# Reordering the vector, scalar and tensor engine streams around the attention-to-MLP handover, the third MLP stage and the down projection

A Trainium2 kernel in raw Bass, reviewed for correctness before it was run.

## The reference

~~~python
import numpy as np
import jax
import jax.numpy as jnp
def _softmax(x, axis=-1):
    return jax.nn.softmax(x, axis=axis)
def _gelu(x):
    return jax.nn.gelu(x, approximate=True)
def _silu(x):
    return jax.nn.silu(x)
def _sigmoid(x):
    return jax.nn.sigmoid(x)
def _layernorm(x, axis=-1, eps=1e-05):
    m = jnp.mean(x, axis=axis, keepdims=True)
    v = jnp.var(x, axis=axis, keepdims=True)
    return (x - m) / jnp.sqrt(v + eps)
def _scatter_add(tgt, idx, src, axis=0):
    return tgt.at[idx].add(src)
def _segment_sum(src, seg, n):
    return jax.ops.segment_sum(src, seg, n)
kernel_name = 'mk_sandwich_d1_jaxref_r8_2f93e9'
def setup_inputs(seed: int=0):
    np.random.seed(seed)
    _w = jnp.asarray
    def _L0_attn_setup():
        import math
        import jax, jax.numpy as jnp
        import numpy as np
        N_HEAD = 16
        key = jax.random.key(seed)
        k1, k2, k3, k4 = jax.random.split(key, 4)
        B, T, C, R = (4, 256, 128, 64)
        std = 0.02
        return {'hidden_states': jax.random.normal(k1, (B, T, C), dtype=jnp.float32), 'W_basis': jax.random.normal(k2, (R, C), dtype=jnp.float32) * std, 'W_v': jax.random.normal(k3, (C, C), dtype=jnp.float32) * std, 'b_v': jnp.zeros((C,), dtype=jnp.float32), 'W_o': jax.random.normal(k4, (C, C), dtype=jnp.float32) * std, 'b_o': jnp.zeros((C,), dtype=jnp.float32)}
    _L0_attn_in = _L0_attn_setup()
    def _L0_ffn_setup():
        import jax, jax.numpy as jnp
        import numpy as np
        D_IN, D_HID = (128, 512)
        def _ternary(key, shape):
            return jax.random.randint(key, shape, -1, 2).astype(jnp.float32)
        def _tlin(x, w, s):
            return jnp.einsum('bsi,oi->bso', x, w) * s
        key = jax.random.key(seed)
        ks = jax.random.split(key, 12)
        inv = lambda fan: 1.0 / np.sqrt(fan).astype(np.float32)
        return {'x': jax.random.normal(ks[0], (4, 256, D_IN), dtype=jnp.float32), 'w1_w': _ternary(ks[1], (D_HID, D_IN)), 'w1_s': jax.random.uniform(ks[2], (D_HID,), dtype=jnp.float32) * inv(D_IN), 'w2_w': _ternary(ks[3], (D_HID, D_IN)), 'w2_s': jax.random.uniform(ks[4], (D_HID,), dtype=jnp.float32) * inv(D_IN), 'h1_w': _ternary(ks[5], (D_HID, D_HID)), 'h1_s': jax.random.uniform(ks[6], (D_HID,), dtype=jnp.float32) * inv(D_HID), 'h2_w': _ternary(ks[7], (D_HID, D_HID)), 'h2_s': jax.random.uniform(ks[8], (D_HID,), dtype=jnp.float32) * inv(D_HID), 'w3_w': _ternary(ks[9], (D_IN, D_HID)), 'w3_s': jax.random.uniform(ks[10], (D_IN,), dtype=jnp.float32) * inv(D_HID)}
    _L0_ffn_in = _L0_ffn_setup()
    _d = {'L0_attn_hidden_states': _L0_attn_in['hidden_states'], 'L0_attn_W_basis': _L0_attn_in['W_basis'], 'L0_attn_W_v': _L0_attn_in['W_v'], 'L0_attn_b_v': _L0_attn_in['b_v'], 'L0_attn_W_o': _L0_attn_in['W_o'], 'L0_attn_b_o': _L0_attn_in['b_o'], 'L0_ffn_w1_w': _L0_ffn_in['w1_w'], 'L0_ffn_w1_s': _L0_ffn_in['w1_s'], 'L0_ffn_w2_w': _L0_ffn_in['w2_w'], 'L0_ffn_w2_s': _L0_ffn_in['w2_s'], 'L0_ffn_h1_w': _L0_ffn_in['h1_w'], 'L0_ffn_h1_s': _L0_ffn_in['h1_s'], 'L0_ffn_h2_w': _L0_ffn_in['h2_w'], 'L0_ffn_h2_s': _L0_ffn_in['h2_s'], 'L0_ffn_w3_w': _L0_ffn_in['w3_w'], 'L0_ffn_w3_s': _L0_ffn_in['w3_s']}
    _x0 = _d['L0_attn_hidden_states']
    _d['L0_attn_hidden_states'] = jax.random.normal(jax.random.fold_in(jax.random.key(seed), 1), (8, 1024, 128), dtype=_x0.dtype)
    del _x0
    return _d
def reference(L0_attn_hidden_states, L0_attn_W_basis, L0_attn_W_v, L0_attn_b_v, L0_attn_W_o, L0_attn_b_o, L0_ffn_w1_w, L0_ffn_w1_s, L0_ffn_w2_w, L0_ffn_w2_s, L0_ffn_h1_w, L0_ffn_h1_s, L0_ffn_h2_w, L0_ffn_h2_s, L0_ffn_w3_w, L0_ffn_w3_s):
    def _L0_attn_ref(hidden_states, W_basis, W_v, b_v, W_o, b_o):
        import math
        import jax, jax.numpy as jnp
        import numpy as np
        N_HEAD = 16
        B, T, C = hidden_states.shape
        nh = N_HEAD
        hd = C // nh
        R = W_basis.shape[0]
        latent = hidden_states @ W_basis.T
        v = hidden_states @ W_v.T + b_v
        v = v.reshape(B, T, nh, hd).transpose(0, 2, 1, 3)
        scores = jnp.einsum('bqr,bkr->bqk', latent, latent) * (1.0 / math.sqrt(R))
        causal = jnp.tril(jnp.ones((T, T), dtype=bool))
        scores = jnp.where(causal[None, :, :], scores, -jnp.inf)
        att = jax.nn.softmax(scores, axis=-1)
        y = jnp.einsum('bqk,bhkd->bhqd', att, v)
        y = y.transpose(0, 2, 1, 3).reshape(B, T, C)
        out = y @ W_o.T + b_o
        return out
    def _L0_ffn_ref(x, w1_w, w1_s, w2_w, w2_s, h1_w, h1_s, h2_w, h2_s, w3_w, w3_s):
        import jax, jax.numpy as jnp
        import numpy as np
        D_IN, D_HID = (128, 512)
        def _ternary(key, shape):
            return jax.random.randint(key, shape, -1, 2).astype(jnp.float32)
        def _tlin(x, w, s):
            return jnp.einsum('bsi,oi->bso', x, w) * s
        h = jax.nn.silu(_tlin(x, w1_w, w1_s)) * _tlin(x, w2_w, w2_s)
        h = jax.nn.gelu(_tlin(h, h1_w, h1_s), approximate=False)
        h = jax.nn.gelu(_tlin(h, h2_w, h2_s), approximate=False)
        return _tlin(h, w3_w, w3_s)
    x = L0_attn_hidden_states
    x = x + _layernorm(_L0_attn_ref(_layernorm(x, axis=-1), L0_attn_W_basis, L0_attn_W_v, L0_attn_b_v, L0_attn_W_o, L0_attn_b_o), axis=-1)
    x = x + _layernorm(_L0_ffn_ref(_layernorm(x, axis=-1), L0_ffn_w1_w, L0_ffn_w1_s, L0_ffn_w2_w, L0_ffn_w2_s, L0_ffn_h1_w, L0_ffn_h1_s, L0_ffn_h2_w, L0_ffn_h2_s, L0_ffn_w3_w, L0_ffn_w3_s), axis=-1)
    return x
_drawn_inputs = setup_inputs
def setup_inputs(seed=0):
    import zlib
    import numpy as np
    out = dict(_drawn_inputs(seed))
    spreads = {'L0_attn_b_v': (0.0, 0.1), 'L0_attn_b_o': (0.0, 0.1)}
    factors = {}
    for name, (base, spread) in spreads.items():
        noise = np.random.default_rng([zlib.crc32(name.encode()), seed]).standard_normal(out[name].shape)
        drawn = base * np.exp(spread * noise) if base else spread * noise
        out[name] = jnp.asarray(drawn.astype(out[name].dtype))
    for name, factor in factors.items():
        out[name] = (out[name] * factor).astype(out[name].dtype)
    return out
~~~

## The kernel before

This version passed the check below.

Parts that the change does not touch are left out, as marked.

~~~python
from contextlib import ExitStack
import concourse.bass as bass
from concourse import mybir
F32 = mybir.dt.float32
F32R = mybir.dt.float32r
BF16 = mybir.dt.bfloat16
I32 = mybir.dt.int32
U32 = mybir.dt.uint32
ALU = mybir.AluOpType
ACT = mybir.ActivationFunctionType
AX_X = mybir.AxisListType.X
P = 128
BANK = 512
EPS = 1e-5
NEG = -3.0e38
def layer_kernel(nc, x, w_basis_dup_t, w_v, w_o_t, b_v, b_o, w_mlp_t, s_mlp, s_down, out):
    T = x.shape[1]
    B = x.shape[0]
    C = x.shape[2]
    R = w_basis_dup_t.shape[1] // 2
    HID = w_mlp_t.shape[1]
    KC = HID // P
    NT = T // P
    HALVES = T // BANK
    G = B * T // BANK
    GT = BANK // P
    SCALE = float(R) ** -0.5
    assert C == P and 2 * R == P and HALVES == 2 and B % 2 == 0
    chunks = [(j, q, min(BANK, T - q)) for j in range(NT) for q in range(j * P, T, BANK)]
    NCH = len(chunks)
# ... lines 31 to 35 left out
    NMX = len(max_chunks)
    W1, W2, WH1, WH2, W3 = 0, 1, 2, 2 + KC, 2 + 2 * KC
    WK = W3 + 1
    W_STEP = 3
    w_late = range(W_STEP * (B // 2 - 1), WK)
    assert w_mlp_t.shape[0] == WK * P and KC * C == HID
    with ExitStack() as ctx:
        def sb(name, shape, dt=F32, scope=ctx):
            return scope.enter_context(nc.sbuf_tensor(name, shape, dt))
        def sem(name):
            return ctx.enter_context(nc.semaphore(name))
# ... lines 47 to 72 left out
        o_ln = sb("o_ln", [P, NT, C])
        xn2 = sb("xn2", [P, GT, C])
        xt_hi = sb("xt_hi", [P, 1, BANK], F32R)
        xt_lo = sb("xt_lo", [P, 1, BANK], F32R)
# ... lines 77 to 95 left out
        with ExitStack() as two:
# ... lines 97 to 103 left out
            h3_full = sb("h3_full", [P, 2, BANK], F32, two)
            h3_hi = sb("h3_hi", [P, KC, BANK], F32R, two)
            h3_lo = sb("h3_lo", [P, KC, BANK], F32R, two)
            yt = sb("yt", [P, BANK], F32, two)
            y_ln = sb("y_ln", [P, GT, C], F32, two)
        with ExitStack() as one:
            ps = lambda name, shape: one.enter_context(nc.psum_tensor(name, shape, F32))
# ... lines 111 to 114 left out
        with ExitStack() as two:
            ps = lambda name, shape: two.enter_context(nc.psum_tensor(name, shape, F32))
            ps_t = ps("ps_t", [P, GT, P])
            ps_y = ps("ps_y", [P, GT, P])
            ps_g = ps("ps_g", [P, 2, BANK])
            ps_u = ps("ps_u", [P, 2, BANK])
# ... lines 121 to 161 left out
        both_var = sem("both_var")
        both_ready = sem("both_ready")
        xn2_ready = sem("xn2_ready")
        t2_done = sem("t2_done")
# ... lines 166 to 179 left out
        h3_hi_ready = sem("h3_hi_ready")
        h3_ready = sem("h3_ready")
        y_done = sem("y_done")
        yt_ready = sem("yt_ready")
        y_back = sem("y_back")
# ... lines 185 to 193 left out
        def aggregate(v, steps, stats, mean, var, d, eps):
            n = C // 2
            v.tensor_tensor(mean, stats[:, :, 1], stats[:, :, 4], ALU.add)
            steps.then(v.tensor_tensor(d, stats[:, :, 1], stats[:, :, 4], ALU.subtract))
            v.tensor_scalar(mean, mean, 0.5, None, ALU.mult)
            v.scalar_tensor_tensor(out=var, in0=stats[:, :, 2], scalar=2 * n * eps,
                                   in1=stats[:, :, 5], op0=ALU.add, op1=ALU.add)
# ... lines 201 to 203 left out
        AGGREGATE_STEPS = 2
        x_cols, y_cols = slice(0, GT), slice(GT, 2 * GT)
        LN1_STEPS = 2 + AGGREGATE_STEPS
        POST_STEPS = 1 + AGGREGATE_STEPS + 1
        BOTH_STEPS = 1 + AGGREGATE_STEPS
        block = ctx.enter_context(nc.Block())
        @block.sync
        def _(sp):
# ... lines 212 to 224 left out
            sp.dma_start(s_down_col[:], s_down).then_inc(s_loaded, 16)
            outr = out.rearrange("b (h t p) c -> (b h) p t c", p=P, t=GT)
            with sp.Fori(0, G) as g:
                sp.wait_ge(out_ready, g + 1)
                sp.dma_start(outr[bass.ds(g, 1)].rearrange("g p t c -> (g p) t c"),
                             x_sb[:, bass.ts(g, GT), :]).then_inc(out_stored, 16)
            sp.wait_ge(out_stored, 16 * G)
        @block.gpsimd
        def _(pool):
# ... lines 234 to 262 left out
            def add_x1(b):
                pool.wait_ge(o_ln_ready, b + 1)
                xs = x_sb[:, bass.ts(b, NT), :]
                pool.tensor_tensor(xs, xs, o_ln[:], ALU.add).then_inc(x1_ready, 1)
            def rstd_both(n, cols=slice(None)):
                pool.wait_ge(both_var, n + 1)
                pool.tensor_tensor(ln_rstd[:, cols], ln_var[:, cols], minus_half[:, cols],
                                   ALU.pow).then_inc(both_ready, 1)
            def lo_weights(k):
                pool.wait_ge(w_hi_ready, k + 1)
# ... lines 273 to 294 left out
            def add_y(g):
                pool.wait_ge(y_ln_ready, g + 1)
                xs = x_sb[:, bass.ts(g, GT), :]
                pool.tensor_tensor(xs, xs, y_ln[:], ALU.add).then_inc(out_ready, 1)
            rstd_both(1, x_cols)
# ... lines 300 to 305 left out
            for g in range(G - 2, G + 2):
                rstd_both(g + 1, y_cols)
                add_y(g - 2)
        @block.scalar
        def _(act):
# ... lines 311 to 344 left out
            def round_xt(g):
                act.wait_ge(t2_done, g + 1)
                act.copy(xt_hi[:, 0, :], ps_t[:].rearrange("p t c -> p (t c)")).then_inc(xt2_hi_ready, 1)
            def step(b, p, prep=True, norm=True, weights=()):
                if prep:
                    copy_xt(b + 1)
# ... lines 351 to 354 left out
                exp(b, 2)
                if not prep:
                    round_xt(0)
                copy_o(b, p, 0)
# ... lines 359 to 361 left out
                copy_o(b, p, 2)
                for k in weights:
                    hi_weights(k)
                copy_o(b, p, 3)
# ... lines 366 to 382 left out
            with act.Fori(0, B // 2 - 1) as i:
                step(2 * i, 0, weights=[W_STEP * i, W_STEP * i + 1])
                step(2 * i + 1, 1, weights=[W_STEP * i + 2])
            step(B - 2, 0, norm=False, weights=w_late)
            step(B - 1, 1, prep=False, norm=False)
            def silu(g, c):
                act.wait_ge(g_done, KC * g + c + 1)
                act.activation(gate[:, c % 2, :], ps_g[:, c % 2, :], ACT.Silu,
                               scale=scales[:, 0, c:c + 1]).then_inc(gate_ready, 1)
            def hi_h1(g, c):
                act.wait_ge(gated, KC * g + c + 1)
                act.copy(h1_hi[:, c, :], h1_full[:, c, :]).then_inc(h1_hi_ready, 1)
            def gelu2(g, c):
                act.wait_ge(h2_done, KC * g + c + 1)
                if c >= 2:
                    act.wait_ge(h2_ready, KC * g + c - 1)
                act.activation(h2_full[:, c % 2, :], ps_h[:, c % 2, :], ACT.Gelu,
                               scale=scales[:, 2, c:c + 1]).then_inc(h2_act, 1)
            def hi_h2(g, c):
                act.wait_ge(h2_act, KC * g + c + 1)
                act.copy(h2_hi[:, c, :], h2_full[:, c % 2, :]).then_inc(h2_hi_ready, 1)
            def gelu3(g, c):
                act.wait_ge(h3_done, KC * g + c + 1)
                if c >= 2:
                    act.wait_ge(h3_ready, KC * g + c - 1)
                act.activation(h3_full[:, c % 2, :], ps_h[:, c % 2, :], ACT.Gelu,
                               scale=scales[:, 3, c:c + 1]).then_inc(h3_act, 1)
            def hi_h3(g, c):
                act.wait_ge(h3_act, KC * g + c + 1)
                act.copy(h3_hi[:, c, :], h3_full[:, c % 2, :]).then_inc(h3_hi_ready, 1)
            def scale_y(g):
                act.wait_ge(y_done, g + 1)
                act.activation(yt[:], ps_y[:].rearrange("p t n -> p (t n)"), ACT.Copy,
                               scale=s_down_col[:, 0:1]).then_inc(yt_ready, 1)
            def mlp_step(g, has_t=True, has_3=True, has_y=True, last_o=False):
                silu(g, 0)
                silu(g, 1)
                if last_o:
                    copy_o(B - 1, 1, NT - 3)
                if has_3:
                    hi_h2(g - 1, KC - 1)
                if has_y:
                    scale_y(g - 2)
                hi_h1(g, 0)
                silu(g, 2)
                hi_h1(g, 1)
                silu(g, 3)
                hi_h1(g, 2)
                if last_o:
                    copy_o(B - 1, 1, NT - 2)
                if has_3:
                    gelu3(g - 1, 0)
                hi_h1(g, 3)
                if last_o:
                    copy_o(B - 1, 1, NT - 1)
                if has_3:
                    hi_h3(g - 1, 0)
                if has_t:
                    round_xt(g + 1)
                if has_3:
                    for c in range(1, KC):
                        gelu3(g - 1, c)
                        hi_h3(g - 1, c)
                for c in range(KC):
                    gelu2(g, c)
                    if c < KC - 1:
                        hi_h2(g, c)
            act.wait_ge(s_loaded, 32)
            mlp_step(0, has_3=False, has_y=False, last_o=True)
            mlp_step(1, has_y=False)
            with act.Fori(2, G - 1) as g:
                mlp_step(g)
            mlp_step(G - 1, has_t=False)
            hi_h2(G - 1, KC - 1)
            scale_y(G - 2)
            for c in range(KC):
                gelu3(G - 1, c)
                hi_h3(G - 1, c)
            scale_y(G - 1)
        @block.vector
        def _(v):
            def setup():
                v.wait_ge(w_attn_loaded, 80)
                v.tensor_copy(b_v_bc[:], b_v_col[:].to_broadcast([P, P])).then_inc(setup_dve, 1)
                v.wait_ge(setup_pe, 1)
                v.tensor_copy(w_vo[:], ps_prep[:, 0, 0:P]).then_inc(setup_dve, 1)
                v.wait_ge(setup_pe, 2)
                v.tensor_tensor(b_vo_bc[:], ps_prep[:, 1, 0:P], b_o_bc[:], ALU.add).then_inc(setup_dve, 1)
            half_tiles = [list(range(NT // 2)), list(range(NT // 2, NT))]
            def ln1_stats(b, half):
                if half == 0:
                    v.wait_ge(x_loaded, 16 * (b + 1))
                for t in half_tiles[half]:
                    ins = v.bn_stats(bn[:, t, :], x_sb[:, bass.ds(b * NT + t, 1), :])
                ins.then_inc(ln1_step, 1)
            def ln1_variance(b):
                v.wait_ge(ln1_step, LN1_STEPS * b + 2)
                aggregate(v, Steps(v, ln1_step, LN1_STEPS * b + 2), bn[:], ln_mean[:], ln_var[:],
                          ln_t[:], EPS).then_inc(ln1_var, 1)
            def ln1_scale(b):
                v.wait_ge(ln1_rstd, b + 1)
                v.scalar_tensor_tensor(out=ln_bias[:], in0=ln_mean[:], scalar=-1.0, in1=ln_rstd[:],
                                       op0=ALU.mult, op1=ALU.mult).then_inc(ln1_ready, 1)
            def lo_lat(b, p):
                for h in range(HALVES):
                    s = slice(h * BANK, (h + 1) * BANK)
                    v.wait_ge(hi_ready, HALVES * b + h + 1)
                    v.tensor_copy(lat_hl[p][0:R, s], lat_hh[p][0:R, s])
                    v.tensor_tensor(lat_hl[p][R:P, s], ps_prep[R:P, h, :],
                                    lat_hh[p][R:P, s].bitcast(F32), ALU.subtract)
                    v.tensor_tensor(lat_l1[p][0:R, s], ps_prep[0:R, h, :],
                                    lat_hh[p][0:R, s].bitcast(F32), ALU.subtract).then_inc(lo_ready, 1)
            def bias_values(b, p):
                for h in range(HALVES):
                    v.wait_ge(val_done, HALVES * b + h + 1)
                    n = BANK // P
                    v.tensor_tensor(values[p][:, h * n:(h + 1) * n, 0:C],
                                    ps_prep[:, h, :].rearrange("p (t c) -> p t c", c=C),
                                    b_vo_bc[:].unsqueeze(1).to_broadcast([P, n, C]),
                                    ALU.add).then_inc(val_ready, 1)
            def take_max(b, n):
                t, k, width = max_chunks[n]
                v.wait_ge(max_scores_done, NMX * b + n + 1)
                v.reduce_max(row_max[:, k // BANK, t:t + 1], ps_max[:, n % 2, 0:width],
                             AX_X).then_inc(max_ready, 1)
            def join_max(b):
                v.wait_ge(max_ready, NMX * (b + 1))
                two = slice(BANK // P, NT)
                v.tensor_tensor(row_max[:, 0, two], row_max[:, 0, two], row_max[:, 1, two],
                                ALU.max).then_inc(max_joined, 1)
            def post_stats(b, p, tiles):
                for t in tiles:
                    v.wait_ge(o_ready, NT * b + t + 1)
                    ins = v.bn_stats(post_bn[:, t, :], o_sb[p][:, t, 0:C])
                return ins
            def post_variance(b, p, ins):
                st = Steps(v, post_step, POST_STEPS * b)
                st.then(ins)
                r = o_sb[p][:, :, C]
                v.scalar_tensor_tensor(out=post_r2[:], in0=r, scalar=EPS, in1=r,
                                       op0=ALU.mult, op1=ALU.mult)
                st.then(aggregate(v, st, post_bn[:], post_mean[:], post_v[:], post_t[:], 0.0))
                v.tensor_tensor(post_v[:], post_v[:], post_r2[:], ALU.add).then_inc(post_var, 1)
            def post_normalise(b, p, tiles):
                for t in tiles:
                    ins = v.tensor_scalar(o_ln[:, t, :], o_sb[p][:, t, 0:C], post_mean[:, t:t + 1],
                                          post_rstd[:, t:t + 1], ALU.subtract, ALU.mult)
                if tiles[-1] == NT - 1:
                    ins.then_inc(o_ln_ready, 1)
            def prep_step(b, p, last=False):
                lo_lat(b + 1, 1 - p)
                take_max(b + 1, 0)
                take_max(b + 1, 1)
                if not last:
                    ln1_stats(b + 2, 0)
                bias_values(b + 1, 1 - p)
                take_max(b + 1, 2)
                if last:
                    both_variance(0, (x1_stats(0, 0), x1_stats(1, GT))[1])
                else:
                    ln1_stats(b + 2, 1)
                take_max(b + 1, 3)
                if not last:
                    ln1_variance(b + 2)
                take_max(b + 1, 4)
                post_stats(b, p, range(0, 2))
                if last:
                    v.wait_ge(both_ready, 1)
                    normalise_x1(0, 0)
                else:
                    ln1_scale(b + 2)
                post_stats(b, p, range(2, 4))
                for n in range(5, 8):
                    take_max(b + 1, n)
                post_stats(b, p, [4])
                take_max(b + 1, 8)
                post_stats(b, p, [5])
                for n in range(9, NMX):
                    take_max(b + 1, n)
                join_max(b + 1)
                if last:
                    v.wait_ge(w_lo_ready, WK)
                    v.tensor_reduce(lo_max[:], w_lo[:].rearrange("p k n -> p (k n)").bitcast(U32),
                                    AX_X, ALU.max).then_inc(flag_step, 1)
                post_variance(b, p, post_stats(b, p, [6, 7]))
                if last:
                    v.wait_ge(flag_step, 2)
                    v.tensor_scalar(lo_flag[:], ps_prep[0:1, 1, 0:1], 0.0, None,
                                    ALU.is_gt).then_inc(flag_step, 1)
                v.wait_ge(post_ready, b + 1)
                post_normalise(b, p, range(NT))
            def x1_stats(g, first):
                for t in range(GT):
                    ins = v.bn_stats(bn[:, first + t, :], x_sb[:, bass.ds(g * GT + t, 1), :])
                return ins
            def both_variance(n, ins, cols=slice(None)):
                st = Steps(v, both_step, BOTH_STEPS * n)
                st.then(ins)
                aggregate(v, st, bn[:, cols], ln_mean[:, cols], ln_var[:, cols], ln_t[:, cols],
                          EPS).then_inc(both_var, 1)
            def normalise_x1(g, first=0):
                for t in range(GT):
                    a = first + t
                    ins = v.tensor_scalar(xn2[:, t, :], x_sb[:, bass.ds(g * GT + t, 1), :],
                                          ln_mean[:, a:a + 1], ln_rstd[:, a:a + 1],
                                          ALU.subtract, ALU.mult)
                ins.then_inc(xn2_ready, 1)
            def lo_xt(g):
                v.wait_ge(xt2_hi_ready, g + 1)
                v.tensor_tensor(xt_lo[:, 0, :], ps_t[:].rearrange("p t c -> p (t c)"),
                                xt_hi[:, 0, :].bitcast(F32), ALU.subtract).then_inc(xt2_ready, 1)
            def gate_h1(g, c):
                v.wait_ge(gate_ready, KC * g + c + 1)
                v.wait_ge(u_done, KC * g + c + 1)
                v.scalar_tensor_tensor(out=h1_full[:, c, :], in0=ps_u[:, c % 2, :],
                                       scalar=scales[:, 1, c:c + 1], in1=gate[:, c % 2, :],
                                       op0=ALU.mult, op1=ALU.mult).then_inc(gated, 1)
            def lo_h1(g, c):
                v.wait_ge(h1_hi_ready, KC * g + c + 1)
                v.tensor_tensor(h1_lo[:, c, :], h1_full[:, c, :], h1_hi[:, c, :].bitcast(F32),
                                ALU.subtract).then_inc(h1_ready, 1)
            def lo_h2(g, c):
                v.wait_ge(h2_hi_ready, KC * g + c + 1)
                v.tensor_tensor(h2_lo[:, c, :], h2_full[:, c % 2, :], h2_hi[:, c, :].bitcast(F32),
                                ALU.subtract).then_inc(h2_ready, 1)
            def lo_h3(g, c):
                v.wait_ge(h3_hi_ready, KC * g + c + 1)
                v.tensor_tensor(h3_lo[:, c, :], h3_full[:, c % 2, :], h3_hi[:, c, :].bitcast(F32),
                                ALU.subtract).then_inc(h3_ready, 1)
            def y_stats(g):
                v.wait_ge(y_back, g + 1)
                for t in range(GT):
                    ins = v.bn_stats(bn[:, GT + t, :], ps_y[:, t, :])
                return ins
            def normalise_y(g, first=False):
                if not first:
                    v.wait_ge(out_ready, g)
                for t in range(GT):
                    a = GT + t
                    ins = v.tensor_scalar(y_ln[:, t, :], ps_y[:, t, :], ln_mean[:, a:a + 1],
                                          ln_rstd[:, a:a + 1], ALU.subtract, ALU.mult)
                ins.then_inc(y_ln_ready, 1)
            def mlp_step(g, has_x=True, has_t=True, has_3=True, has_y=True, first_y=False,
# ... lines 626 to 634 left out
                if has_3 and has_x:
                    if wait_x1:
                        v.wait_ge(x1_ready, B)
                    ins = x1_stats(g + 2, 0)
                lo_h1(g, 2)
                if has_y:
                    ins = y_stats(g - 2)
                if not has_3:
                    lo_h1(g, 3)
                    ins = x1_stats(g + 2, 0)
                cols = slice(None) if has_x and has_y else x_cols if has_x else y_cols
                both_variance(g + 1, ins, cols)
                if has_3:
                    lo_h1(g, 3)
                    lo_h3(g - 1, 0)
                if has_t:
                    lo_xt(g + 1)
                if last_post:
                    post_variance(B - 1, 1, post_stats(B - 1, 1, range(NT)))
                if has_3:
                    lo_h3(g - 1, 1)
                v.wait_ge(both_ready, g + 2)
                if has_y:
                    normalise_y(g - 2, first_y)
                if has_3:
                    lo_h3(g - 1, 2)
                if has_x:
                    normalise_x1(g + 2)
                if has_3:
                    lo_h3(g - 1, 3)
                for c in range(KC - 1):
                    lo_h2(g, c)
                    if last_post and c < 2:
                        if c == 0:
                            v.wait_ge(post_ready, B)
                        post_normalise(B - 1, 1, half_tiles[c])
            for b in range(2):
                if b:
                    v.wait_ge(xn_ready, HALVES * b)
                ln1_stats(b, 0)
                ln1_stats(b, 1)
                ln1_variance(b)
                if b == 0:
                    setup()
                ln1_scale(b)
            lo_lat(0, 0)
            take_max(0, 0)
            take_max(0, 1)
            bias_values(0, 0)
            for n in range(2, NMX):
                take_max(0, n)
            join_max(0)
            with v.Fori(0, B // 2 - 1) as i:
                for p in range(2):
                    prep_step(2 * i + p, p)
            prep_step(B - 2, 0, last=True)
            lo_xt(0)
            normalise_x1(1, GT)
            v.wait_ge(s_loaded, 32)
            mlp_step(0, has_3=False, has_y=False, last_post=True)
            mlp_step(1, has_y=False)
            mlp_step(2, first_y=True, wait_x1=True)
            with v.Fori(3, G - 2) as g:
                mlp_step(g)
            mlp_step(G - 2, has_x=False)
            mlp_step(G - 1, has_x=False, has_t=False)
            lo_h2(G - 1, KC - 1)
            lo_h3(G - 1, 0)
            lo_h3(G - 1, 1)
            both_variance(G + 1, y_stats(G - 2), y_cols)
            v.wait_ge(both_ready, G + 2)
            normalise_y(G - 2)
            lo_h3(G - 1, 2)
            lo_h3(G - 1, 3)
            both_variance(G + 2, y_stats(G - 1), y_cols)
            v.wait_ge(both_ready, G + 3)
            normalise_y(G - 1)
        @block.tensor
        def _(pe):
            pe.wait_ge(consts_ready, 1)
            pe.wait_ge(w_attn_loaded, 80)
            pe.matmul(ps_prep[:, 0, 0:P], w_v_sb[:], w_o_sb[:], start=True, stop=True).then_inc(setup_pe, 1)
            pe.wait_ge(setup_dve, 1)
            pe.matmul(ps_prep[:, 1, 0:P], b_v_bc[:], w_o_sb[:], start=True, stop=True).then_inc(setup_pe, 1)
            pe.wait_ge(setup_dve, 3)
            def transpose_x(b, first=False):
                if not first:
                    pe.wait_ge(max_row_ready, HALVES * b)
                for t in range(NT):
                    h, c = divmod(t * P, BANK)
                    if c == 0:
                        pe.wait_ge(xn_ready, HALVES * b + h + 1)
                    ins = pe.transpose(ps_prep[:, h, c:c + P], xn[:, t, :], ident[:])
                    if c + P == BANK:
                        ins.then_inc(t_done, 1)
            def latents(b):
                for h in range(HALVES):
                    pe.wait_ge(xt_ready, HALVES * b + h + 1)
                    pe.matmul(ps_prep[:, h, :], w_basis[:], xt[:, h * BANK:(h + 1) * BANK],
                              start=True, stop=True).then_inc(lat_done, 1)
            def make_values(b):
                pe.wait_ge(lo_ready, HALVES * (b + 1))
                for t in range(NT):
                    h, c = divmod(t * P, BANK)
                    ins = pe.matmul(ps_prep[:, h, c:c + P], xt[:, t * P:(t + 1) * P], w_vo[:],
                                    start=True, stop=True)
                    if c + P == BANK:
                        ins.then_inc(val_done, 1)
            def max_scores(b, p, n):
                t, k, width = max_chunks[n]
                if n == 0:
                    pe.wait_ge(lo_ready, HALVES * (b + 1))
                if n >= 2:
                    pe.wait_ge(max_ready, NMX * b + n - 1)
                end = (t + 1) * P
                own = k + width == end
                ins = pe.matmul(ps_max[:, n % 2, 0:width], lat_hh[p][:, t * P:end],
                                lat_hl[p][:, k:k + width], start=True, stop=not own)
                if own:
                    ins = pe.matmul(ps_max[:, n % 2, width - P:width], ident_bf[:], mask_q[:],
                                    start=False, stop=True)
                ins.then_inc(max_scores_done, 1)
# ... lines 757 to 765 left out
            def scores(b, p, j):
# ... lines 767 to 769 left out
                for n, (jj, q, width) in enumerate(chunks):
# ... lines 771 to 778 left out
                    ins = pe.matmul(ps_s[:, n % 2, 0:width], lat_l1[p][:, k], lat_hm[p][:, q:q + width],
                                    start=False, stop=not own)
                    if own:
                        ins = pe.matmul(ps_s[:, n % 2, 0:P], ident_bf[:], mask_k[:], start=False, stop=True)
# ... lines 783 to 803 left out
                scores(b, p, 3)
                attend(b, p, 2)
                scores(b, p, 4)
                maxima(0, 1)
                make_values(b + 1)
                maxima(2)
                attend(b, p, 3)
                maxima(3)
                scores(b, p, 5)
                maxima(4)
                attend(b, p, 4)
                maxima(5, 6)
                scores(b, p, 6)
                maxima(7)
                attend(b, p, 5)
                maxima(8, 9)
                scores(b, p, 7)
                maxima(10, 11)
                attend(b, p, 6)
                lay_max(b + 1)
                attend(b, p, 7)
            transpose_x(0, True)
            latents(0)
            max_scores(0, 0, 0)
            max_scores(0, 0, 1)
            make_values(0)
            for n in range(2, NMX):
                max_scores(0, 0, n)
            lay_max(0)
            with pe.Fori(0, B // 2 - 1) as i:
                for p in range(2):
                    prep_step(2 * i + p, p)
            prep_step(B - 2, 0)
            def transpose_x1(g):
                pe.wait_ge(xn2_ready, g + 1)
                for t in range(GT):
                    ins = pe.transpose(ps_t[:, t, :], xn2[:, t, :], ident[:])
                ins.then_inc(t2_done, 1)
            last = B - 1
            scores(last, 1, 0)
            scores(last, 1, 1)
            transpose_x1(0)
            for t in range(NT - 3):
                attend(last, 1, t)
                scores(last, 1, t + 2)
                if t == 0:
                    pe.wait_ge(flag_step, 1)
                    pe.matmul(ps_prep[0:1, 1, 0:1], lo_max[:], ones[:, 0:1], start=True,
                              stop=True).then_inc(flag_step, 1)
            scores(last, 1, NT - 1)
            pe.wait_ge(flag_step, 3)
            any_lo = pe.value_load(lo_flag[0:1, 0:1], min_val=0, max_val=1)
            def product(bank, weights, hi, lo, general):
                for k, (chunk, cols) in enumerate(weights):
                    passes = [(w_hi, hi), (w_hi, lo)] + ([(w_lo, hi)] if general else [])
                    for n, (w, h) in enumerate(passes):
                        ins = pe.matmul(bank, w[:, chunk, cols], h[:, k, :], start=(k == 0 and n == 0),
                                        stop=(k == len(weights) - 1 and n == len(passes) - 1))
                return ins
            def columns(c):
                return slice(c * P, (c + 1) * P)
            def up(g, c, general):
                if c == 0:
                    pe.wait_ge(xt2_ready, g + 1)
                if c >= 2:
                    pe.wait_ge(gated, KC * g + c - 1)
                product(ps_g[:, c % 2, :], [(W1, columns(c))], xt_hi, xt_lo, general).then_inc(g_done, 1)
                product(ps_u[:, c % 2, :], [(W2, columns(c))], xt_hi, xt_lo, general).then_inc(u_done, 1)
            def hidden2(g, general, first=False):
                pe.wait_ge(h1_ready, KC * (g + 1))
                for c in range(KC):
                    if first and c < 2:
                        pe.wait_ge(o_ready, NT * B - 1 + c)
                    if c >= 2:
                        pe.wait_ge(h2_act, KC * g + c - 1)
                    elif not first:
                        pe.wait_ge(h3_act, KC * g + c - 1)
                    product(ps_h[:, c % 2, :], [(WH1 + k, columns(c)) for k in range(KC)], h1_hi, h1_lo,
                            general).then_inc(h2_done, 1)
            def hidden3(g, c, general):
                if c == 0:
                    pe.wait_ge(h2_ready, KC * (g + 1))
                if c >= 2:
                    pe.wait_ge(h3_act, KC * g + c - 1)
                product(ps_h[:, c % 2, :], [(WH2 + k, columns(c)) for k in range(KC)], h2_hi, h2_lo,
                        general).then_inc(h3_done, 1)
            def down(g, general, first=False):
                pe.wait_ge(h3_ready, KC * (g + 1))
                if not first:
                    pe.wait_ge(y_ln_ready, g)
                product(ps_y[:].rearrange("p t n -> p (t n)"), [(W3, columns(k)) for k in range(KC)],
                        h3_hi, h3_lo, general).then_inc(y_done, 1)
            def transpose_y(g):
                pe.wait_ge(yt_ready, g + 1)
                for t in range(GT):
                    ins = pe.transpose(ps_y[:, t, :], yt[:, t * P:(t + 1) * P], ident[:])
                ins.then_inc(y_back, 1)
            def mlp_step(g, general, has_t=True, has_3=True, has_y=True, first=False):
                if first:
                    pe.wait_ge(probs_ready, NCH * B)
                up(g, 0, general)
                up(g, 1, general)
                if first:
                    attend(last, 1, NT - 3)
                if has_t:
                    transpose_x1(g + 1)
                up(g, 2, general)
                up(g, 3, general)
                if first:
                    attend(last, 1, NT - 2)
                    attend(last, 1, NT - 1)
                if has_y:
                    transpose_y(g - 2)
                if has_3:
                    for c in range(KC):
                        hidden3(g - 1, c, general)
                hidden2(g, general, first)
                if has_3:
                    down(g - 1, general, not has_y)
            def mlp(general):
                mlp_step(0, general, has_3=False, has_y=False, first=True)
                mlp_step(1, general, has_y=False)
                with pe.Fori(2, G - 1) as g:
                    mlp_step(g, general)
                mlp_step(G - 1, general, has_t=False)
                for c in range(KC):
                    hidden3(G - 1, c, general)
                    if c == 1:
                        transpose_y(G - 2)
                down(G - 1, general)
                transpose_y(G - 1)
            with pe.If(any_lo):
                mlp(True)
            with pe.Else():
                mlp(False)
def kernel(**inputs):
    import numpy as np
    import concourse.bacc as bacc
    from concourse import mybir as mb
    from concourse.bass_utils import run_bass_kernel_spmd
    def a(name):
        return np.asarray(inputs[name])
    wb = a("L0_attn_W_basis").T
    names = ("w1", "w2", "h1", "h2")
    w3 = a("L0_ffn_w3_w").T.reshape(-1, 128, 128).transpose(1, 0, 2).reshape(128, -1)
    in_map = {
        "x": a("L0_attn_hidden_states"),
        "w_basis_dup_t": np.concatenate([wb, wb], axis=1),
        "w_v": a("L0_attn_W_v"),
        "w_o_t": a("L0_attn_W_o").T,
        "b_v": a("L0_attn_b_v").reshape(-1, 1),
        "b_o": a("L0_attn_b_o").reshape(1, -1),
        "w_mlp_t": np.concatenate([a(f"L0_ffn_{n}_w").T for n in names] + [w3], axis=0),
        "s_mlp": np.stack([a(f"L0_ffn_{n}_s").reshape(-1, 128).T for n in names], axis=1),
        "s_down": a("L0_ffn_w3_s").reshape(-1, 1),
    }
    nc = bacc.Bacc("TRN2", target_bir_lowering=False, num_devices=1)
    arrays, args = {}, []
    for name, value in in_map.items():
        value = np.ascontiguousarray(value)
        arrays[name + "_dram"] = value
        args.append(nc.dram_tensor(name + "_dram", value.shape, mb.dt.from_np(value.dtype),
                                   kind="ExternalInput").ap())
    x = in_map["x"]
    args.append(nc.dram_tensor("out_dram", x.shape, mb.dt.from_np(x.dtype), kind="ExternalOutput").ap())
    layer_kernel(nc, *args)
    r = run_bass_kernel_spmd(nc, [arrays], core_ids=[0])
    return r.results[0]["out_dram"]
~~~

## The change

The change shortens waits between engines without altering any arithmetic. In the last preparation step it spreads the first MLP layernorm statistics and moves their aggregation and normalisation behind the last row maxima. In the MLP it issues the second GELU of the third stage before the first rounding copy, and it lets the down projection start on each hidden chunk as that chunk becomes ready. At the end, the statistics of the second-to-last output group are taken earlier.

~~~diff
--- before.py
+++ after.py
@@ -435,13 +435,15 @@
                 hi_h1(g, 3)
                 if last_o:
                     copy_o(B - 1, 1, NT - 1)
                 if has_3:
+                    gelu3(g - 1, 1)
                     hi_h3(g - 1, 0)
                 if has_t:
                     round_xt(g + 1)
                 if has_3:
-                    for c in range(1, KC):
+                    hi_h3(g - 1, 1)
+                    for c in range(2, KC):
                         gelu3(g - 1, c)
                         hi_h3(g - 1, c)
                 for c in range(KC):
                     gelu2(g, c)
@@ -537,20 +539,17 @@
                     ln1_stats(b + 2, 0)
                 bias_values(b + 1, 1 - p)
                 take_max(b + 1, 2)
                 if last:
-                    both_variance(0, (x1_stats(0, 0), x1_stats(1, GT))[1])
+                    x1_stats(0, 0)
                 else:
                     ln1_stats(b + 2, 1)
                 take_max(b + 1, 3)
                 if not last:
                     ln1_variance(b + 2)
                 take_max(b + 1, 4)
                 post_stats(b, p, range(0, 2))
-                if last:
-                    v.wait_ge(both_ready, 1)
-                    normalise_x1(0, 0)
-                else:
+                if not last:
                     ln1_scale(b + 2)
                 post_stats(b, p, range(2, 4))
                 for n in range(5, 8):
                     take_max(b + 1, n)
@@ -560,11 +559,14 @@
                 for n in range(9, NMX):
                     take_max(b + 1, n)
                 join_max(b + 1)
                 if last:
+                    both_variance(0, x1_stats(1, GT))
                     v.wait_ge(w_lo_ready, WK)
                     v.tensor_reduce(lo_max[:], w_lo[:].rearrange("p k n -> p (k n)").bitcast(U32),
                                     AX_X, ALU.max).then_inc(flag_step, 1)
+                    v.wait_ge(both_ready, 1)
+                    normalise_x1(0, 0)
                 post_variance(b, p, post_stats(b, p, [6, 7]))
                 if last:
                     v.wait_ge(flag_step, 2)
                     v.tensor_scalar(lo_flag[:], ps_prep[0:1, 1, 0:1], 0.0, None,
@@ -698,11 +700,11 @@
                 mlp_step(g)
             mlp_step(G - 2, has_x=False)
             mlp_step(G - 1, has_x=False, has_t=False)
             lo_h2(G - 1, KC - 1)
+            both_variance(G + 1, y_stats(G - 2), y_cols)
             lo_h3(G - 1, 0)
             lo_h3(G - 1, 1)
-            both_variance(G + 1, y_stats(G - 2), y_cols)
             v.wait_ge(both_ready, G + 2)
             normalise_y(G - 2)
             lo_h3(G - 1, 2)
             lo_h3(G - 1, 3)
@@ -852,10 +854,12 @@
                               stop=True).then_inc(flag_step, 1)
             scores(last, 1, NT - 1)
             pe.wait_ge(flag_step, 3)
             any_lo = pe.value_load(lo_flag[0:1, 0:1], min_val=0, max_val=1)
-            def product(bank, weights, hi, lo, general):
+            def product(bank, weights, hi, lo, general, ready=None, before=0):
                 for k, (chunk, cols) in enumerate(weights):
+                    if ready is not None:
+                        pe.wait_ge(ready, before + k + 1)
                     passes = [(w_hi, hi), (w_hi, lo)] + ([(w_lo, hi)] if general else [])
                     for n, (w, h) in enumerate(passes):
                         ins = pe.matmul(bank, w[:, chunk, cols], h[:, k, :], start=(k == 0 and n == 0),
                                         stop=(k == len(weights) - 1 and n == len(passes) - 1))
@@ -887,13 +891,12 @@
                     pe.wait_ge(h3_act, KC * g + c - 1)
                 product(ps_h[:, c % 2, :], [(WH2 + k, columns(c)) for k in range(KC)], h2_hi, h2_lo,
                         general).then_inc(h3_done, 1)
             def down(g, general, first=False):
-                pe.wait_ge(h3_ready, KC * (g + 1))
                 if not first:
                     pe.wait_ge(y_ln_ready, g)
                 product(ps_y[:].rearrange("p t n -> p (t n)"), [(W3, columns(k)) for k in range(KC)],
-                        h3_hi, h3_lo, general).then_inc(y_done, 1)
+                        h3_hi, h3_lo, general, h3_ready, KC * g).then_inc(y_done, 1)
             def transpose_y(g):
                 pe.wait_ge(yt_ready, g + 1)
                 for t in range(GT):
                     ins = pe.transpose(ps_y[:, t, :], yt[:, t * P:(t + 1) * P], ident[:])
@@ -927,9 +930,9 @@
                     mlp_step(g, general)
                 mlp_step(G - 1, general, has_t=False)
                 for c in range(KC):
                     hidden3(G - 1, c, general)
-                    if c == 1:
+                    if c == 0:
                         transpose_y(G - 2)
                 down(G - 1, general)
                 transpose_y(G - 1)
             with pe.If(any_lo):
~~~

## The check

The check is the build for the chip, then a run in the instruction-level simulator with its race detector on. The run must end, and the outputs must be finite and agree with the reference within bounds. The ways it can end:

A. it passes
B. a data race: two accesses to the same memory (SBUF, PSUM or DRAM) that nothing orders, a PSUM bank conflict among them
C. a semaphore race: a wait that different increments can meet, or an increment or clear that is not ordered with a wait and can change what the wait sees
D. deadlock or hang: instructions wait on each other for ever, whether the build finds the cycle, the simulator stops, or the run times out
E. NaN or inf turns up in an output or on the way
F. wrong values: finite, but they differ from the reference by more than the check allows
G. a read of memory that was never written or still holds another tile's data, or an access out of bounds
H. the build refuses the kernel: no space, an operand or instruction that the hardware rules do not allow, or a check of the builder such as low-precision accumulation
I. the chip stops the program with an error

## The review, before the run

**Down projection (tensor engine), checked first.** The single wait `pe.wait_ge(h3_ready, KC * (g + 1))` becomes `pe.wait_ge(ready, before + k + 1)` with `before = KC * g`.
- For k = 0..3 the targets are 4g+1 to 4g+4, so the last one equals the old target.
- `lo_h3(g, k)` increments once per chunk, after waiting for `h3_hi_ready`. It therefore covers both `h3_hi[:, k]` and `h3_lo[:, k]`.
- The first write to `ps_y` can now come earlier. `y_ln_ready >= g` is still waited for first, and it covers `normalise_y(g-1)`, the bank's last reader. For g = 0, the bank's earlier flag use is closed by `pe.wait_ge(flag_step, 3)`.

**Reuse of `h3_full`, `h3_hi` and `h3_lo`.** `gelu3(g, c)` has no `h3_ready` wait for c < 2.
- Its order comes from `h3_done`. `hidden3(g, c)` follows `down(g-1)` on the tensor engine, and that still ends by waiting for 4g.
- Every `lo_h3(g-1, *)` is therefore finished before slot 0 or 1 is overwritten, including by the moved `gelu3(g-1, 1)`.
- The same chain protects `h3_hi` and `h3_lo` against the earlier `down` reads.

**Scalar order in `mlp_step`.** The sequence is now gelu3(0), hi_h1(3), gelu3(1), hi_h3(0), round_xt, hi_h3(1), then chunks 2 and 3.
- `hidden3(g-1, 1)` has no `h3_act` wait, so `gelu3(g-1, 1)` cannot wait on a later scalar instruction.
- `gelu3(g-1, 2)` needs `lo_h3(g-1, 0)`, which needs `hi_h3(g-1, 0)`, issued earlier.
- The vector engine consumes lo_h3(0), lo_xt, lo_h3(1), which matches the new production order.
- `xt_hi` is single-buffered, and `up(g, 2)` and `up(g, 3)` still read it after `transpose_x1(g+1)`. `round_xt(g+1)` stays behind `hi_h1(g, 3)`, whose `gated` value requires `u_done` of chunk 3. This is safe.

**Last preparation step (vector engine).**
- `x1_stats(0, 0)` writes `bn[:, 0:4]` early, and `x1_stats(1, GT)` writes `bn[:, 4:8]` after `join_max`. No `ln1_stats` runs in between, and `post_stats` uses `post_bn`.
- `st.then(ins)` hangs on the later `bn_stats`. In-order completion covers the earlier four, as in the old version.
- `both_step` still starts at 0 for n = 0, and `both_var` and `both_ready` still count one.
- `ln_mean` and `ln_rstd` are read only after `v.wait_ge(both_ready, 1)`.
- `transpose_x1(0)` waits for `xn2_ready` 1, now behind `w_lo_ready >= 11`. The late weights 9 and 10 are rounded in the scalar engine's step B-2, before it reaches `round_xt(0)`. Normalisation precedes the `flag_step >= 2` wait, so no cycle forms through the flag matmul.

**Least trusted place.** The Pool engine's position of `rstd_both(0)` is not shown.
- If it precedes `lo_weights(9)` and `lo_weights(10)`, `both_variance(0, ...)` must come before the `w_lo_ready` wait, and it does. If it follows them, that also works. It also still precedes `post_variance(B-2)`.
- A deadlock would need vector work up to `join_max(B-1)`, or scalar copies feeding it, to depend on Pool work behind `rstd_both(0)`. One example is a one-slot weight staging buffer, with `hi_weights(10)` waiting for `lo_weights(9)`. The two consecutive `hi_weights` calls in each even step make that unlikely.

**Tail.** `transpose_y(G-2)` after `hidden3(G-1, 0)` needs `scale_y(G-2)`, which the scalar engine issues before `gelu3(G-1, 0)`.
- `hidden3(G-1, 0)` needs `lo_h2(G-1, 3)`, which precedes the moved `y_stats(G-2)`, so no loop closes.
- Pool's last iterations run `rstd_both` for G-1, G, G+1 and G+2, matching vector order.
- `normalise_y(G-2)` still precedes `lo_h3(G-1, 2)`, and `down(G-1)` waits for `y_ln_ready >= G-1`.

**Build and numerics.** No shape, dtype, allocation or operand changes. The wait expression has the same form as `KC * g + c - 1`. The matmul order and the `start`/`stop` flags within each accumulation are unchanged.

Chances: A 90%, B 3%, C 1%, D 4%, E 0.3%, F 0.7%, G 0.4%, H 0.5%, I 0.1%.
Forecast: A.

## The result

The version passed the check.

## Which parts matter

Each of these was run through the same check:

- the change without its part at lines 549 to 564 (from `if last:`) of the kernel before: deadlocked ("DeadlockException: Deadlock detected! / simulate(): machine quiescent with 40 timeline(s) still parked — deadlock: /   core 0 I-1695: parked on SemWait { wait: SyncWait { sync_type: semaphore, id: 141, ant_name: Some("both_ready"), wait_mode: sem_ge_imm, wait_value: Some(1), wait_reg: None }, receive_overhead_ns: 7 }")
- the change without its part at lines 895 to 931 (from `h3_hi, h3_lo, general).then_inc(y_done, 1)`) of the kernel before: failed with a data race ("RaceCondition: Single-core race (core 0) / READ(h3_lo) without proper synchronization with prior op WRITE(h3_lo) which is DVE instruction #557, but this READ is only synchronized with DVE instructions through #556. / Prior Instruction I-1898 : DVE TensorTensor wait:S[h3_hi_ready]>=3 out=[dt.float32r@h3_lo_set+1024:[[2048, 128], [1, 512]]] in=[dt.float32@h3_full_set:[[1024, 128], [1, 512]], dt.float32@h3_hi_set+1024:[[2048, 128], [1, 512]]] op=AluOpType.subtract  update:S[h3_ready]++1")

## Why

The change moves waits and instructions around. It adds no semaphore and changes no increment. With HID = 512 and B·T = 8·1024, KC = 4 and G = 16.

**Down projection, decided by a run.** The old entry wait on `h3_ready` became `pe.wait_ge(ready, before + k + 1)`. With `before = KC * g` the targets are 4g+1 to 4g+4. `lo_h3` increments once per chunk, after waiting for that chunk's `hi_h3`, so each target covers both `h3_hi[:, k]` and `h3_lo[:, k]`.

Leaving out the part at 895 to 931 drops the new arguments, while line 891's wait stays removed. `down` then waits for no `h3_ready` at all.
- The race names the write with `h3_hi_ready>=3` at `h3_lo_set+1024`, which is `lo_h3(0, 2)`: chunk 2, element 2·512.
- The read is ordered only through DVE #556. In vector `mlp_step(1)`, `has_y` is false, so `lo_h3(0, 1)` precedes `lo_h3(0, 2)` with nothing but the `both_ready` wait between them.
- Chunks 0 and 1 are covered by accident. `hidden2(1)` waits for `h3_act` 4, and `gelu3(0, 3)` had waited for `h3_ready` 2.
- Nothing else orders chunk 2, and the new wait does.

The run stops at this early `down`, so it says nothing about the `c == 0` edit in the same part.

**First MLP statistics, decided by a run.** The part at 549 to 564 removes the early `v.wait_ge(both_ready, 1)` and adds `both_variance(0, x1_stats(1, GT))` after `join_max`. Without it, line 541 has already lost its `both_variance` call and the early wait is still there.
- The waiter is that vector wait in `prep_step(B - 2, 0, last=True)`.
- Its release needs `both_var` 1, through `rstd_both`. The next vector call that could raise `both_var` is in `mlp_step(0)`, behind the waiter in the same stream.
- The report shows the wait on `both_ready` for 1. The edits of this move are one unit.

In the passing version `both_variance` comes first, then the weight reduction, then the wait and `normalise_x1(0, 0)`. `normalise_x1` must also stay ahead of `v.wait_ge(flag_step, 2)`. The tensor engine issues `transpose_x1(0)`, which needs `xn2_ready`, before the matmul that raises `flag_step` to 2. Normalising after that wait would close a cycle (not run).

**Scalar order.** `gelu3(g - 1, 1)` now precedes `hi_h3(g - 1, 0)`. It waits only for `h3_done`, and `hidden3(g-1, 1)` waits for no `h3_act`. Its slot of `h3_full` is free: the tensor engine runs `down(g-2)` before `hidden3(g-1, ·)`, and `down(g-2)` ends by waiting for every `lo_h3(g-2, ·)`. Hoisting `gelu3(g-1, 2)` the same way would hang. It waits for `lo_h3(g-1, 0)`, which needs the `hi_h3(g-1, 0)` that would then stand behind it (not run).

**`xt_hi`, a single buffer.** `t2_done` alone does not protect it, since `up(g, 2)` and `up(g, 3)` follow `transpose_x1(g+1)`. `round_xt` remains behind `hi_h1(g, 3)`, whose `gated` count implies `u_done` of chunk 3. In steps with `has_3`, `gelu3(g-1, 0)` gives the same order, since `hidden3(g-1, 0)` follows `up(g, 3)` on the tensor engine. Moving `round_xt` ahead of both would lose the order there (not run).

**Tail.** The moved `y_stats(G - 2)` stands before `lo_h3(G - 1, 0)` and needs `transpose_y(G - 2)`. That needs `scale_y(G - 2)`, which precedes `gelu3(G - 1, 0)` on the scalar engine, and `hidden3(G-1, 0)`, whose `lo_h2(G - 1, KC - 1)` precedes `y_stats`. No loop closes.

**Not settled.** No run isolates the scalar reorder or the tail moves. The Pool position of `rstd_both(0)`, the body of `Steps` and the PSUM bank overlay are in lines left out. Whether the kernel became faster is not shown.

## On a chip

The Trainium skill's PSUM page says that two engines on one bank and quadrant at once raise an error on the chip, so the earlier start of `down` on `ps_y` rests, for every group but the first, on the `y_ln_ready` wait in the code. No run on a chip is shown, and nothing shown measures whether the new order saves time.

## The review in hindsight

The forecast was right. The deciding step was replacing the single wait by its four targets, "4g+1 to 4g+4", and checking that one `lo_h3` increment covers both halves of a chunk. The run without those arguments confirmed that the new waits carry the order for chunk 2 of the first `down`.

The review also placed `normalise_x1(0, 0)` before the `flag_step` wait and `both_variance` before its consumer, and the deadlocked run bears out the latter. It followed reuse of `h3_full` through `down(g-1)` to `hidden3(g, c)`, which is the chain that holds.

One statement went further than the code shown: "the bank's earlier flag use" treats `ps_y` as sharing a bank with the flag's `ps_prep`, while the overlay is not shown. The passing run showed no race there. The review did not notice that chunks 0 and 1 of the first `down` are also ordered by other waits.

## What to carry to other kernels

When one wait on a full count is split into waits per chunk, check that the last target equals the old one and that each increment covers everything the chunk's reader touches. Other waits may order the first chunks by accident, as here, so check each chunk on its own. When a producer and its wait are moved in an engine's stream, treat all the edits as one unit: a wait left ahead of the only instruction that can release it deadlocks.
